# A change to a kernel

A Trainium2 kernel in raw Bass. Each change is traced through the code before it is run; then its result is given, and at the end why.

## The inputs

From the reference program:

~~~python
kernel_name = 'mk_early_fusion_d1_tok_img1024_r4_0dfabd'
~~~

The reference program's inputs, by name, type and shape:

~~~text
x: float32 [16, 3, 128, 128]
txt: float32 [16, 77, 256]
L0_tok_ln1_g: float32 [768]
L0_tok_ln1_b: float32 [768]
L0_tok_W: float32 [256, 768]
L0_tok_b: float32 [256]
L0_tok_ln2_g: float32 [256]
L0_tok_ln2_b: float32 [256]
L0_attn_wq: float32 [256, 256]
L0_attn_bq: float32 [256]
L0_attn_wk: float32 [256, 256]
L0_attn_bk: float32 [256]
L0_attn_wv: float32 [256, 256]
L0_attn_bv: float32 [256]
L0_attn_wp: float32 [256, 256]
L0_attn_bp: float32 [256]
L0_ffn_W1: float32 [8, 256, 512]
L0_ffn_b1: float32 [8, 512]
L0_ffn_W3: float32 [8, 256, 512]
L0_ffn_b3: float32 [8, 512]
L0_ffn_W2: float32 [8, 512, 256]
L0_ffn_b2: float32 [8, 256]
L0_ffn_Wg: float32 [256, 8]
L0_ffn_bg: float32 [8]
L0_ffn_Wf: float32 [256, 256]
L0_ffn_bf: float32 [256]
~~~

## The kernel

This version passes the check below. Parts that the changes do not touch are left out, as marked.

~~~python
import concourse.bass as bass
from concourse import mybir
from contextlib import ExitStack
from collections import namedtuple
import math
Step = namedtuple("Step", "j half quarter z x")
def early_fusion_block(nc, A, out):
    fp32 = mybir.dt.float32
    bf16 = mybir.dt.bfloat16
    fp16 = mybir.dt.float16
    ALU = mybir.AluOpType
    ACT = mybir.ActivationFunctionType
    AX = mybir.AxisListType
    P = 128
    B = 16
    C, PS = 3, 16
    G = 8
    IMG = G * G
    TXT = 77
    T = IMG + TXT
    TL = T - P
    N = B * T
    D = 256
    KD = D // P
    H, HD = 16, 16
    E, HID = 8, 512
    MH = HID // P
    NI = G
    NT = NI + (TXT + 7) // 8
    LAST = TXT - 8 * (NT - NI - 1)
    NP = NT * P
    EPS = 1e-5
    BIG = -1e30
    SCALE = HD ** -0.5
    FC = C * PS * PS // P
    QG = [(0, 0, 8), (0, 8, 8), (1, 0, 6), (1, 6, 5), (1, 11, 5), (2, 0, 16)]
    PART = [(0, IMG), (IMG, T - LAST), (T - LAST, T)]
    SROWS = 3 * HD
    TS = 160
    NS = 4
    WM = KD * HID
    WE = 2 * KD * HID + MH * D
# ... lines 43 to 48 stand in the diff
        part, b0, n = g
        return v.rearrange("p (b t) -> p b t", t=T)[:, b0:b0 + n, PART[part][0]:PART[part][1]]
    def tile_cols(v, g):
        part, b0, n = g
        if part == 0:
            return v[:, 0:NI * P].rearrange("p (w b hh) -> p b hh w", w=NI, b=B)[:, b0:b0 + n]
        if part == 1:
            return v[:, NI * P:(NT - 1) * P].rearrange("p (j b t) -> p b j t", b=B, t=8)[:, b0:b0 + n]
        o = (NT - 1) * P
        return v[:, o + LAST * b0:o + LAST * (b0 + n)].rearrange("p (b t) -> p b t", t=LAST)
    def tile_order(v, b, part):
        if part == 0:
            return v[:, :, 0:NI * P].rearrange("p k (w c) -> p k w c", c=P)[:, :, :, 8 * b:8 * b + 8].rearrange(
                "p k w hh -> p k hh w")
        if part == 1:
            return v[:, :, NI * P:(NT - 1) * P].rearrange("p k (j c) -> p k j c", c=P)[:, :, :, 8 * b:8 * b + 8]
        o = (NT - 1) * P + LAST * b
        return v[:, :, o:o + LAST]
    def dram_tile(v, i):
        if i < NI:
            return v[:, i:IMG:G, :]
        a = IMG + 8 * (i - NI)
        return v[:, a:min(a + 8, T), :]
# ... lines 72 to 74 left out
    v_dram = nc.dram_tensor("v_scratch", (B, T, 2 * H * (HD + 1)), fp16, kind="Internal").ap()
    ctx = ExitStack()
    with ctx:
        def sb(name, shape, dt=fp32):
            return ctx.enter_context(nc.sbuf_tensor(name, shape, dt))
        def sem(name):
            return ctx.enter_context(nc.semaphore(name))
        ident = sb("ident", [P, P])
        identb = sb("identb", [P, P], bf16)
        identh = sb("identh", [P, P], fp16)
        mask_q = sb("mask_q", [P, P], bf16)
        mask_k = sb("mask_k", [P, P], bf16)
        mask_l = sb("mask_l", [32, T], bf16)
        tri = sb("tri", [P, E, E])
        ones = sb("ones", [P, P])
        onesb = sb("onesb", [P, P], bf16)
        before = sb("before", [P, P], bf16)
# ... lines 92 to 112 left out
        img = shared_a.rearrange("p (c y x) -> p c y x", c=C, y=PS)
        qk = shared_b.bitcast(fp16).rearrange("p (w s n) -> p w s n", w=4, s=2)
        xnT = shared_c[:, :].rearrange("p (k n) -> p k n", k=KD)
# ... lines 116 to 124 left out
        crow = shared_c[:, 0:D]
        lnraw = shared_c[0:4, D:D + C * P]
        NB = 6
        bqkv_raw = shared_c[0:NB, 1024:1024 + P]
# ... lines 129 to 134 left out
        rows = spare[:, 0:4 * D].rearrange("p (r d) -> p r d", d=D)
        BTOK, G2, B2 = range(3)
        rows_h = sb("rows_h", [P, 2, D])
        BP, BF = range(2)
        bg_row = sb("bg_row", [P, E])
        wqkv = spare[:, 4 * D:10 * D].rearrange("p (w k d) -> p w k d", w=3, k=KD)
# ... lines 141 to 143 left out
        st = sb("st", [P, NT, 3, 6])
        mv = sb("mv", [P, NT, 2])
        ve = sb("ve", [P, NT])
        sd = sb("sd", [P, NT])
        rstd = sb("rstd", [P, NT])
        xn = sb("xn", [P, 2, D])
        vt = spare[:, 10 * D:10 * D + 2 * H * (HD + 1)].bitcast(fp16).rearrange("p (b s h d) -> p b s h d", b=2, s=2, h=H)
# ... lines 151 to 223 left out
        jge = attended[:, 0:NST * E].rearrange("p (j e) -> p j e", e=E)
        jcol = pl_words[:, 0:8 * NST].rearrange("p (r j) -> p r j", j=NST)
        src_i = sb("src_i", [P, NST], i32)
        dst_i = sb("dst_i", [P, NST], i32)
        tab = sb("tab", [1, NST], i32)
# ... lines 229 to 246 stand in the diff
        d_u = sem("u_ready"); d_sl = sem("s_lo"); d_sT = sem("sT_copied"); d_y = sem("y_ready")
        d_mt = sem("mixed_ready"); d_o = sem("o_ready")
        a_wt = sem("wT_copied"); a_sd = sem("std_ready"); a_tT = sem("patchT_copied"); a_xT = sem("xnT_copied")
        a_hi = sem("qk_hi"); a_vh = sem("v_hi"); a_ph = sem("exp_hi"); a_ex = sem("exp_done"); a_aT = sem("attnT_copied"); a_wh = sem("w_hi")
        a_x2 = sem("x2f_copied"); a_x2h = sem("x2_hi"); a_ge = sem("gate_exp"); a_xh = sem("x_hi"); a_t3 = sem("h3_copied")
        a_s = sem("silu_done"); a_sh = sem("s_hi"); a_b = sem("biases_copied"); a_m = sem("first_weighed"); a_fT = sem("mixT_copied")
        p_wt = sem("wT_done"); p_cr = sem("crow_done"); p_tT = sem("patchT_done"); p_emb = sem("embed_done")
        p_xT = sem("xnT_done"); p_v = sem("v_done"); p_qk = sem("qk_done"); p_S = sem("S_done"); p_St = sem("St_done")
        p_mT = sem("mT_done"); p_pv = sem("pv_done"); p_aT = sem("attnT_done"); p_pj = sem("proj_done")
# ... lines 256 to 262 stand in the diff
        def step(j):
            return Step(j, j // 2, j // 4, j % 2, j % 4)
        def shifted_step(t, n):
            return Step(t.j + n, t.half + (t.z + n) // 2, t.quarter + (t.x + n) // 4, (t.z + n) % 2, (t.x + n) % 4)
        def over_tiles(eng, body):
# ... lines 268 to 282 left out
        def _(sp):
            sp.dma_start(wtok[:, :, :], A["L0_tok_W"].rearrange("(m p) f -> p m f", p=P)).then_inc(s_ws, 16)
            for c in range(C):
                sp.dma_start(shared_a[:, 2048 * c:2048 * (c + 1)],
                             A["x"][:, c, :, :].rearrange("b (hh y) x -> b hh (y x)", y=PS)).then_inc(s_img, 16)
            sp.wait_ge(d_h0, 1)
            for j in range(NT - NI):
                i = NI + j
                sp.dma_start(h[0:tile_rows(i), i, :], A["txt"][:, 8 * j:min(8 * j + 8, TXT), :]).then_inc(s_txt, 16)
# ... lines 292 to 301 stand in the diff
                    sp.dma_start(qk_dram[w // 2, k, P * (w % 2):P * (w % 2) + P, :], qk[:, w, k, :]).then_inc(s_qkout, 16)
            sp.wait_ge(s_vout[0], 16 * (NT // 2))
            sp.wait_ge(s_vout[1], 16 * (NT // 2))
            sp.wait_ge(s_qkout, 16 * 8)
            sp.wait_ge(c_br, 4)
            def load_stack(b):
                z = b % NS
                if b >= NS:
                    sp.wait_ge(p_pv, b - NS + 1)
                t0 = b * T
                for w, dst, parts in ((0, Qs, (0, 1, 0)), (1, Ks, (0, 0, 1))):
                    for r, s in enumerate(parts):
                        sp.dma_start(stack(dst, b, HD * (r + 1), slice(0, H), slice(0, T), HD * r),
                                     qk_dram[w, s, :, t0:t0 + T].rearrange("(h d) t -> d h t", d=HD)
                                     ).then_inc(s_stack[z], 16)
                sp.dma_start(Vm[:, z, :, :, :].rearrange("p s h d -> p (s h d)"), v_dram[b, 0:P, :]).then_inc(s_stack[z], 16)
                sp.dma_start(Vl[:, z, :, :, :].rearrange("p s h d -> p (s h d)"), v_dram[b, P:T, :]).then_inc(s_stack[z], 16)
            def load_mrow(b):
                sp.wait_ge(d_mT, b + 1)
                sp.dma_start(stack(Qs, b, SROWS + 2, slice(0, H), slice(0, T), SROWS), mT[:, b % 2, :]).then_inc(s_mrow[b % 2], 16)
# ... lines 322 to 329 left out
            sp.wait_ge(d_pl, 5 * B)
            sp.dma_start(wf[:, :, :], A["L0_ffn_Wf"].rearrange("(k p) n -> p k n", p=P)).then_inc(s_wf, 16)
            for g, (t0, n) in enumerate(GG):
                sp.wait_ge(d_x2l, g + 1)
                sp.dma_start(x2_dram[P * t0:P * (t0 + n), :].rearrange("(t p) n -> p t n", p=P),
                             x2hl[:, t0:t0 + n, :, :].rearrange("p t s d -> p t (s d)")).then_inc(s_x2, 16)
            sp.wait_ge(d_y, NST)
            sp.wait_ge(s_y[0], 16 * ((NST + 1) // 2))
            sp.wait_ge(s_y[1], 16 * (NST // 2))
            for g, (t0, n) in enumerate(GG):
                full = n if t0 + n < NT else n - 1
                for k in range(2):
                    o = NP * k + P * t0
                    sp.dma_start(gy[k][:, t0:t0 + full, :], y_dram[o:o + P * full, :].rearrange("(t p) d -> p t d", p=P)
                                 ).then_inc(s_gy[g], 16)
                    if full < n:
                        o += P * full
                        sp.dma_start(gy[k][0:tile_rows(NT - 1), NT - 1, :], y_dram[o:o + tile_rows(NT - 1), :]).then_inc(s_gy[g], 16)
            for i in range(NT):
                sp.wait_ge(d_o, i + 1)
                sp.dma_start(dram_tile(out, i), ot[0:tile_rows(i), i % 2, :]).then_inc(s_out[i % 2], 16)
            sp.wait_ge(s_out[0], 16 * (NT // 2))
# ... lines 352 to 369 stand in the diff
                nc.gpsimd.memset(t[:, :, :], v)
            nc.gpsimd.memset(vt[:, :, 0, :, :], 1.0)
            nc.gpsimd.memset(vt[:, :, 1, :, :], 0.0)
            nc.gpsimd.memset(pl_words[:, :], 0.0)
            nc.gpsimd.memset(shift[:, :], 10.0 * math.log(2.0))
            o = P + NT
            nc.gpsimd.iota(iota_i[:, 0:P], [[1, P]], base=0, channel_multiplier=0)
# ... lines 377 to 387 stand in the diff
            select(mask_l[:, :], ALU.is_ge, BIG, P, [[-1, T]], 1)
            select(before[:, :], ALU.is_ge, 1.0, 0, [[-1, P]], 1)
            select(tri[:, :, :], ALU.is_gt, 0.0, 0, [[-1, E], [1, E]], 0)
            select(sel[:, :, :], ALU.not_equal, 1.0, 0, [[-1, E], [0, P]], 1)
            select(bmask[:, :], ALU.is_ge, 0.0, 0, [[-TL, H // KD]], 1)
            select(qtmp[:, :, :], ALU.not_equal, 1.0, 0, [[-TL, H // KD], [-1, TL]], 1)
# ... lines 394 to 400 stand in the diff
            nc.gpsimd.tensor_copy(jh[:, :], jv)
            nc.gpsimd.tensor_scalar(place[:, 0, :], jv[:, 0:NT], 1.0, 1.0, ALU.mult, ALU.add)
# ... lines 403 to 411 stand in the diff
            pool.wait_ge(c_br, 1)
            nc.gpsimd.tensor_copy(brow[32:32 + E, :], braw[32:32 + E, :]).then_inc(c_br, 1)
            pool.wait_ge(c_br, 2)
            nc.gpsimd.tensor_tensor(brow[32:32 + E, :], braw[32:32 + E, :], brow[32:32 + E, :], ALU.subtract).then_inc(c_br, 1)
            pool.wait_ge(c_br, 3)
            pool.wait_ge(p_emb, NI)
            nc.gpsimd.memset(Qs, 0.0)
            nc.gpsimd.memset(Ks, 1.0).then_inc(c_br, 1)
            pool.wait_ge(d_xn, NT)
            pool.wait_ge(d_bp, 1)
            nc.gpsimd.tensor_tensor(h[:, :, :], h[:, :, :], rows_h[:, BP:BP + 1, :].to_broadcast([P, NT, D]), ALU.add).then_inc(c_hb, 1)
            def load_w(u):
                w = A["L0_ffn_W" + "132"[u % 3]][u // 3].rearrange("(k p) n -> p k n", p=P)
# ... lines 425 to 427 left out
            for u in range(3 * E):
                pool.wait_ge(a_wh, u + 1)
                o = WM * (u % 3)
                nc.gpsimd.tensor_tensor(wres[:, 1, u // 3, o:o + WM], stage[:, u % 2, :], wres[:, 0, u // 3, o:o + WM],
                                        ALU.subtract).then_inc(c_w, 1)
# ... lines 433 to 443 left out
            nc.gpsimd.tensor_tensor(h[:, :, :], h[:, :, :], rows_h[:, BF:BF + 1, :].to_broadcast([P, NT, D]), ALU.add).then_inc(c_hf, 1)
            for j in range(NST):
                if j + NX < NST:
                    pool.wait_ge(p_X, j + 1)
                    gather(j + NX)
                pool.wait_ge(d_y, j + 1)
                pool.indirect_dma_start(out=y_dram[:, :], out_offset=bass.IndirectOffsetOnAxis(ap=dst_i[:, j:j + 1], axis=0),
# ... lines 451 to 488 stand in the diff
                nc.scalar.activation(flat_cols(qk[:, w, 0, :], g), qk_bank(u), ACT.Identity,
                                     bias=bqk[:, w:w + 1]).then_inc(a_hi, 1)
            def keep_attended(b):
                act.wait_ge(p_aT, b + 1)
                o = bank(7, KD * T).rearrange("p (k t) -> p k t", k=KD)
                nc.scalar.copy(tile_order(aT, b, 0), o[:, :, 0:IMG].rearrange("p k (hh w) -> p k hh w", w=G))
                nc.scalar.copy(tile_order(aT, b, 1), o[:, :, IMG:T - LAST].rearrange("p k (j t) -> p k j t", t=8))
                nc.scalar.copy(tile_order(aT, b, 2), o[:, :, T - LAST:T]).then_inc(a_aT, 1)
            for b in range(B):
                for hf in range(2):
                    act.wait_ge(p_St, 3 * b + hf + 1)
                    for q in range(2):
                        if 4 * b + 2 * hf >= 2:
                            act.wait_ge(d_pl, 5 * b + 2 * hf + q - 1 if hf else 5 * b - 2 + q)
                        nc.scalar.activation(pm[q], bank(2 + q), ACT.Exp, bias=shift[:, 0:1], scale=SCALE).then_inc(a_ex, 1)
                    if b and not hf:
                        act.wait_ge(p_pv, b)
                    for q in range(2):
                        act.wait_ge(a_ex, 5 * b + 2 * hf + q + 1)
                        nc.scalar.copy(pw[:, 0, HQ * (2 * hf + q):HQ * (2 * hf + q + 1), :].rearrange("p h q -> p (h q)"), pm[q]
                                       ).then_inc(a_ph, 1)
                act.wait_ge(p_St, 3 * b + 3)
                if b:
                    act.wait_ge(d_pl, 5 * b)
# ... lines 513 to 516 left out
                nc.scalar.copy(plw[:, 0, :, :, :].rearrange("p k h q -> p (k h q)"), pl_words[:, :]).then_inc(a_ph, 1)
                if b:
                    keep_attended(b - 1)
                for u in range(3 * b // 2, 3 * (b + 1) // 2):
                    act.wait_ge(s_we[u % 2], 16 * (u // 2 + 1))
# ... lines 522 to 528 stand in the diff
                if i >= 2:
                    act.wait_ge(p_lg, i - 1)
                nc.scalar.copy(x2f[:, i % 2, :, :].rearrange("p k n -> p (k n)"), bank(2 + i % 2, D)).then_inc(a_x2, 1)
                if i % 6 == 3:
                    t0, n = GG[i // 6]
                    act.wait_ge(d_x2, t0 + n)
                    nc.scalar.copy(x2hl[:, t0:t0 + n, 0, :], xn2[:, t0:t0 + n, :]).then_inc(a_x2h, 1)
# ... lines 536 to 543 left out
            def take_x(t):
                act.wait_ge(p_X, t.j + 1)
                at_least(act, p_H1, t.j - 1)
                nc.scalar.copy(xt[:, t.z, :, :, :].rearrange("p s k n -> p (s k n)"), bank(3, D).bitcast(fp16)).then_inc(a_xh, 1)
            def expert(t):
                act.wait_ge(p_H3, t.j + 1)
                at_least(act, d_u, t.j)
                nc.scalar.copy(t3, bank(0)).then_inc(a_t3, 1)
# ... lines 552 to 558 left out
                nc.scalar.copy(sh[:, t.z, :], ss[:, t.z, :]).then_inc(a_sh, 1)
            take_x(step(0))
            over_tiles(act, expert)
            def weigh_first(i):
# ... lines 563 to 565 left out
                m = tile_rows(i)
# ... lines 567 to 569 left out
            for i in range(NT):
# ... lines 571 to 573 left out
                m = tile_rows(i)
                nc.scalar.copy(fT[:, i % 2, :, 0:m], bank(i % 2, D).rearrange("p (k n) -> p k n", k=KD)[:, :, 0:m]).then_inc(a_fT, 1)
# ... lines 576 to 578 left out
        def _(dve):
            V = nc.vector
            steps = [0]
            def link(ins):
                steps[0] += 1
# ... lines 584 to 660 stand in the diff
                if b and part == 0:
                    dve.wait_ge(d_mc, b)
                if part < 2:
                    V.reduce_max(mx[:, 0, 8 * part:8 * part + 8], ps[:, 0:1024].rearrange("p (h k) -> p h k", h=8), AX.X
                                 ).then_inc(d_mx, 1)
                    return
                dve.wait_ge(d_mx, 2 * b + 2)
                V.reduce_max(mxl[:, 0:3], bank(0, 3 * T).rearrange("p (h k) -> p h k", h=3), AX.X)
                link(V.reduce_max(mxl[:, 3:4], bank(1, T), AX.X))
                link(V.tensor_tensor(mx[:, 1, :].rearrange("p (a j) -> p a j", j=4), mxl[:, :].unsqueeze(2).to_broadcast([P, 4, 4]),
                                     jmask[:, :].unsqueeze(1).to_broadcast([P, 4, 4]), ALU.mult))
                if b:
                    dve.wait_ge(p_mT, b)
                link(V.tensor_scalar(mall[:, :, 0, :], mx[:, :, :], -1.0, None, ALU.mult))
                V.scalar_tensor_tensor(out=mall[:, :, 1, :], in0=mx[:, :, :], scalar=-1.0, in1=mall[:, :, 0, :],
                                       op0=ALU.mult, op1=ALU.subtract).then_inc(d_mc, 1)
# ... lines 677 to 680 left out
            def normalise(b):
                dve.wait_ge(p_pv, b + 1)
                main = bank(5, H * (HD + 1)).rearrange("p (h d) -> p h d", h=H)
                rest = bank(6, H * (HD + 1))[0:QR, :].rearrange("p (k h d) -> p k h d", k=KD, d=HD + 1)
                V.reciprocal(rd[:, :], main[:, :, HD])
                link(V.reciprocal(rdl[0:QR, :], rest[:, :, 0, HD]))
                if b:
                    dve.wait_ge(p_aT, b)
                V.tensor_tensor(at[:, :, :], main[:, :, 0:HD], rd[:, :].unsqueeze(2).to_broadcast([P, H, HD]), ALU.mult)
                for k in range(KD):
                    last = V.scalar_tensor_tensor(out=atl[0:QR, k, :].rearrange("p (h d) -> p h d", d=HD), in0=rest[:, k, :, 0:HD],
                                                  scalar=rdl[0:QR, k:k + 1],
                                                  in1=bmask[0:QR, :].unsqueeze(2).to_broadcast([QR, H // KD, HD]),
                                                  op0=ALU.mult, op1=ALU.mult)
                last.then_inc(d_at, 1)
            def exp_lo(b, u):
                dve.wait_ge(a_ph, 5 * b + u + 1)
                if u < 4:
                    hs = slice(HQ * u, HQ * (u + 1))
                    V.tensor_tensor(pw[:, 1, hs, :].rearrange("p h q -> p (h q)"), pm[u % 2],
                                    pw[:, 0, hs, :].rearrange("p h q -> p (h q)"), ALU.subtract).then_inc(d_pl, 1)
                else:
                    V.tensor_tensor(plw[:, 1, :, :, :].rearrange("p k h q -> p (k h q)"), pl_words[:, :],
                                    plw[:, 0, :, :, :].rearrange("p k h q -> p (k h q)"), ALU.subtract).then_inc(d_pl, 1)
            dve.wait_ge(c_const, 1)
# ... lines 706 to 708 left out
            for b in range(B):
# ... lines 710 to 715 left out
                exp_lo(b, 0)
                exp_lo(b, 1)
                if b + 1 < B:
                    maxima(b + 1, 2)
                for u in range(2, 5):
                    exp_lo(b, u)
            normalise(B - 1)
            dve.wait_ge(c_hb, 1)
            for i in range(NT):
                dve.wait_ge(p_pj, i + 1)
                r = tile_rows(i)
# ... lines 727 to 733 stand in the diff
            V.memset(tally[:, 0, :], 0.0).then_inc(d_, 1)
            steps[0] += 1
            for g, (t0, n) in enumerate(GG):
                t1 = t0 + n
# ... lines 738 to 740 left out
                link(V.tensor_tensor(ln, bank(4 + g % 2, n * E).rearrange("p (t e) -> p t e", e=E),
                                     bg_row[:, :].unsqueeze(1).to_broadcast([P, n, E]), ALU.add))
                link(V.reduce_max(gn, ln, AX.X))
                V.tensor_tensor(ln, ln, gn.unsqueeze(2).to_broadcast([P, n, E]), ALU.subtract).then_inc(d_lg, 1)
                dve.wait_ge(a_x2h, g + 1)
                V.tensor_tensor(x2hl[:, t0:t1, 1, :], xn2[:, t0:t1, :], x2hl[:, t0:t1, 0, :], ALU.subtract).then_inc(d_x2l, 1)
                dve.wait_ge(a_ge, g + 1)
                link(V.reduce_sum(gn, ln, AX.X))
                link(V.reciprocal(gn, gn))
                link(V.tensor_tensor(ln, ln, gn.unsqueeze(2).to_broadcast([P, n, E]), ALU.mult))
                this = ln.unsqueeze(3).to_broadcast([P, n, E, E])
                other = ln.unsqueeze(2).to_broadcast([P, n, E, E])
                V.tensor_tensor(cmp1[:, :, :, :], other, this, ALU.is_gt)
                link(V.tensor_tensor(cmp2[:, :, :, :], other, this, ALU.is_equal))
                link(V.tensor_tensor(cmp2[:, :, :, :], cmp2[:, :, :, :], tri[:, :, :].unsqueeze(1).to_broadcast([P, n, E, E]), ALU.mult))
                link(V.tensor_tensor(cmp1[:, :, :, :], cmp1[:, :, :, :], cmp2[:, :, :, :], ALU.add))
                link(V.reduce_sum(rk[:, t0:t1, :], cmp1[:, :, :, :], AX.X))
                link(V.tensor_scalar(chosen[:, t0:t1, :], rk[:, t0:t1, :], 2.0, None, ALU.is_lt))
                for i in range(t0 + 1, min(t1 + 1, NT)):
                    link(V.tensor_tensor(tally[:, i, :], tally[:, i - 1, :], chosen[:, i - 1, :], ALU.add))
# ... lines 761 to 763 left out
            link(V.tensor_tensor(more[:, :, :], counts.unsqueeze(2).to_broadcast([P, E, NT]),
                                 tv.unsqueeze(1).to_broadcast([P, E, NT]), ALU.is_gt))
            link(V.reduce_sum(tiles_of[:, :], more[:, :, :], AX.X))
            link(V.tensor_tensor(before_e, tiles_of[:, :].unsqueeze(1).to_broadcast([P, E, E]),
                                 tri[:, :, :].rearrange("p a b -> p b a"), ALU.mult))
# ... lines 769 to 793 left out
            V.tensor_scalar(tile_of[:, :, 1, :], tile_of[:, :, 1, :], pv, None, ALU.mult).then_inc(d_oh, 1)
# ... lines 795 to 811 left out
            link(V.scalar_tensor_tensor(out=jcol[:, 3, :], in0=jcol[:, 0, :], scalar=1.0, in1=empty, op0=ALU.is_lt, op1=ALU.mult))
            V.tensor_tensor(jcol[:, 4, :], jcol[:, 1, :], jcol[:, 2, :], ALU.add)
            link(V.tensor_tensor(jcol[:, 5, :], jcol[:, 1, :], jcol[:, 3, :], ALU.add))
            V.tensor_scalar(src_i[:, :], jcol[:, 4, :], -float(P), 0.0, ALU.add, ALU.max)
            V.tensor_scalar(dst_i[:, :], jcol[:, 5, :], -float(P), None, ALU.add).then_inc(d_xi, 1)
            def split_s(t):
                dve.wait_ge(a_sh, t.j + 1)
                at_least(dve, p_T, t.j - 1)
                V.tensor_tensor(sl[:, t.z, :], ss[:, t.z, :], sh[:, t.z, :], ALU.subtract).then_inc(d_sl, 1)
# ... lines 821 to 824 left out
            def take_y(t):
                dve.wait_ge(p_O, t.j + 1)
                at_least(dve, s_y[t.z], t.half * 16)
                V.tensor_copy(yt[:, t.z, :], bank(4 + t.z, D)).then_inc(d_y, 1)
            def expert(t):
# ... lines 830 to 834 left out
                V.tensor_tensor(uu, bank(1), t3, ALU.mult).then_inc(d_u, 1)
# ... lines 836 to 841 left out
            dve.wait_ge(c_hf, 1)
            def finish(i):
                dve.wait_ge(p_f, i + 1)
                if i >= 2:
# ... lines 846 to 864 stand in the diff
                    off = (f // C) * (C * P) + f % C
                    for m in range(KD):
# ... lines 867 to 879 stand in the diff
            def embed(i):
                pe.wait_ge(a_tT, i + 1)
                if i >= 2:
                    pe.wait_ge(d_emb, i - 1)
                for f in range(FC):
                    ch = f * P
                    last = mm(bank(i % 2, D), tT[:, i % 2, ch:ch + P], wTg[:, f, :], start=(f == 0), stop=(f == FC - 1))
                last.then_inc(p_emb, 1)
            for i in range(NI):
                pe.wait_ge(d_tok, i + 1)
                if i >= 2:
                    pe.wait_ge(a_tT, i - 1)
                for f in range(FC):
                    src = (f % C) * (PS * PS) + (f // C) * P
                    o = 2048 + 1024 * (i % 2) + P * f
                    last = tr(ps[:, o:o + P], tokn[:, i % 2, src:src + P], ident[:, :])
                last.then_inc(p_tT, 1)
                if i:
# ... lines 898 to 923 stand in the diff
            for k in range(KD):
                last = mm(bank(6, D), bv[:, k:k + 1].to_broadcast([P, P]), wp[:, k, :], start=(k == 0), stop=(k == KD - 1))
            last.then_inc(p_bv, 1)
            for u in range(4 * len(QG)):
# ... lines 928 to 931 left out
                if u >= 4:
                    pe.wait_ge(d_lo, u - 3)
                for k in range(KD):
                    last = mm(o, wqkv[:, w // 2, k, P * (w % 2):P * (w % 2) + P], tile_cols(xnT[:, k, :], g),
                              start=(k == 0), stop=(k == KD - 1))
                last.then_inc(p_qk, 1)
            def scores(b, part):
# ... lines 939 to 941 left out
                if part:
                    pe.wait_ge(d_mx, 2 * b + part)
                elif b:
                    pe.wait_ge(d_mc, b)
                else:
                    pe.wait_ge(d_lo, 4 * len(QG))
                if part < 2:
                    for q in range(2):
                        for j in range(4):
                            hd = 8 * part + 4 * q + j
                            mm(bank(q)[:, P * j:P * (j + 1)], stack(Qs, b, SROWS, hd, slice(0, P)), stack(Ks, b, SROWS, hd, slice(0, P)),
                               start=(j == 0), stop=False)
                        last = mm(bank(q), identb[:, :], mask_q[:, :].unsqueeze(1).to_broadcast([P, 4, P]), start=False, stop=True)
                    last.then_inc(p_S, 1)
                    return
                for g, (s0, sn) in enumerate(((0, 3), (3, 1))):
# ... lines 958 to 993 left out
            def maxrows(b):
                pe.wait_ge(d_mc, b + 1)
# ... lines 996 to 999 left out
                mm(o[:, P:T], mall[:, 1, :, :].rearrange("p s h -> p (s h)"), qsel[:, :], start=True, stop=True).then_inc(p_mT, 1)
            def weigh(b):
                z = b % NS
                pe.wait_ge(d_pl, 5 * b + 5)
# ... lines 1004 to 1093 left out
            mm(bank(0, E), onesb[0:m, :], chosen[0:m, NT - 1, :], start=False, stop=True).then_inc(p_cnt, 1)
# ... lines 1095 to 1200 left out
~~~

## The check

Each version is built for the chip and then run in the instruction-level simulator with its race detector on. The run must end, and the outputs must be finite and agree with the reference within bounds. A version can fail by a data race, a semaphore race, a deadlock, NaN or inf, wrong values, a read of memory that it has not written, or a refusal by the build. The simulator fills memory that was never written with NaN and refuses most reads of bytes that still belong to an earlier tile.

## Change 1, to the kernel above

~~~diff
--- before.py
+++ after.py
@@ -43,6 +43,7 @@
     NST = (2 * N + E * (P - 1)) // P
     GG = [(0, 6), (6, 6), (12, 6)]
     QR = H // KD * TL
+    ORDER = list(range(NI, NT)) + list(range(NI))
     def tile_rows(i):
         return P if i < NT - 1 else B * LAST
     def flat_cols(v, g):
@@ -229,18 +230,18 @@
         ps = ctx.enter_context(nc.psum_tensor("ps", [P, 8 * 512], fp32))
         def bank(k, n=512):
             return ps[:, 512 * k:512 * k + n]
-        s_ws = sem("wtok_in"); s_img = sem("image_in"); s_par = sem("params_in"); s_wt2 = sem("weights_in")
+        s_ws = sem("wtok_in"); s_img = sem("image_in"); s_par = sem("params_in"); s_col = sem("columns_in"); s_row = sem("rows_in"); s_wt2 = sem("weights_in")
         s_txt = sem("text_in"); s_wf = sem("wf_in"); s_vout = [sem("v_out0"), sem("v_out1")]; s_qkout = sem("qk_out")
         s_stack = [sem(f"stack_in{z}") for z in range(NS)]; s_mrow = [sem("mrow_in0"), sem("mrow_in1")]
         s_we = [sem("expert_w_in0"), sem("expert_w_in1")]; s_out = [sem("out_done0"), sem("out_done1")]
         s_x2 = sem("x2_out"); s_xg = [sem(f"xg_in{z}") for z in range(NX)]; s_y = [sem("y_out0"), sem("y_out1")]
         s_gy = [sem(f"outputs_in{g}") for g in range(3)]
-        c_const = sem("consts_ready"); c_i0 = sem("consts_step"); c_hb = sem("h_plus_bp"); c_hf = sem("h_plus_bf")
+        c_const = sem("consts_ready"); c_id = sem("ident_ready"); c_i0 = sem("consts_step"); c_hb = sem("h_plus_bp"); c_hf = sem("h_plus_bf")
         c_w = sem("w_split"); c_br = sem("brow_step")
         d_ = sem("vector_steps"); d_h0 = sem("h_tail_zeroed")
         d_ve = sem("var_ready"); d_wg = sem("wT_scaled"); d_crow = sem("crow_ready")
         d_tok = sem("patch_normed"); d_emb = sem("embed_taken"); d_xn = sem("xn_ready"); d_v = sem("v_ready")
-        d_lo = sem("qk_lo"); d_pl = sem("exp_lo"); d_bp = sem("bp_ready"); d_mx = sem("max_taken"); d_mc = sem("max_rows_split")
+        d_lo = sem("qk_lo"); d_pl = sem("exp_lo"); d_bp = sem("bp_ready"); d_g = sem("image_scaled"); d_mx = sem("max_taken"); d_mc = sem("max_rows_split")
         d_mT = sem("mT_ready"); d_at = sem("attn_normed"); d_pr = sem("proj_added"); d_x2 = sem("xn2_ready")
         d_lg = sem("logits_shifted"); d_ch = sem("choice_ready"); d_x2l = sem("x2_lo")
         d_tab = sem("table_ready"); d_oh = sem("pairs_marked"); d_xi = sem("rows_known")
@@ -256,7 +257,7 @@
         p_x2 = sem("x2T_done"); p_lg = sem("logits_done"); p_inv = sem("slots_inverted"); p_cnt = sem("counts_done")
         p_X = sem("xT_done"); p_H3 = sem("h3_done"); p_H1 = sem("h1_done"); p_T = sem("sT_done"); p_O = sem("y_done")
         p_b = sem("biasT_done"); p_bv = sem("bvWp_done"); p_fT = sem("mixT_done"); p_f = sem("final_done")
-        NPAR = 17
+        NPAR = 9
         def at_least(eng, s, n):
             if not (isinstance(n, int) and n <= 0):
                 eng.wait_ge(s, n)
@@ -292,10 +293,10 @@
             for w, name in enumerate(("wq", "wk", "wv", "wp")):
                 sp.dma_start(wqkv[:, w, :, :] if w < 3 else wp[:, :, :], A["L0_attn_" + name].rearrange("(k p) n -> p k n", p=P)).then_inc(s_wt2, 16)
             sp.dma_start(wg[:, :, :], A["L0_ffn_Wg"].rearrange("(k p) n -> p k n", p=P)).then_inc(s_wt2, 16)
-            for i in range(NT):
-                sp.wait_ge(d_v, i + 1)
-                sp.dma_start(dram_tile(v_dram, i), vt[0:tile_rows(i), i % 2, :, :, :].rearrange("p s h d -> p (s h d)")
-                             ).then_inc(s_vout[i % 2], 16)
+            for n, i in enumerate(ORDER):
+                sp.wait_ge(d_v, n + 1)
+                sp.dma_start(dram_tile(v_dram, i), vt[0:tile_rows(i), n % 2, :, :, :].rearrange("p s h d -> p (s h d)")
+                             ).then_inc(s_vout[n % 2], 16)
             for w in range(4):
                 sp.wait_ge(d_lo, len(QG) * (w + 1))
                 for k in range(2):
@@ -352,18 +353,17 @@
             sp.wait_ge(s_out[1], 16 * (NT // 2))
         @block.gpsimd
         def _(pool):
-            for k, name in ((BTOK, "L0_tok_b"), (G2, "L0_tok_ln2_g"), (B2, "L0_tok_ln2_b"),
-                            (4 + BP, "L0_attn_bp"), (4 + BF, "L0_ffn_bf")):
-                pool.dma_start(rows[:, k, :] if k < 4 else rows_h[:, k - 4, :], A[name].rearrange("(o n) -> o n", o=1).to_broadcast([P, D])).then_inc(s_par, 16)
+            nc.gpsimd.memset(ident[:, :], 0.0).then_inc(c_i0, 1)
+            pool.wait_ge(c_i0, 1)
+            nc.gpsimd.affine_select(out=ident[:, :], in_=ident[:, :], compare_op=ALU.not_equal, fill=1.0, base=0,
+                                    pattern=[[-1, P]], channel_multiplier=1).then_inc(c_id, 1)
+            for k, name in ((BP, "L0_attn_bp"), (BF, "L0_ffn_bf")):
+                pool.dma_start(rows_h[:, k, :], A[name].rearrange("(o n) -> o n", o=1).to_broadcast([P, D])).then_inc(s_par, 16)
             pool.dma_start(bg_row[:, :], A["L0_ffn_bg"].rearrange("(o n) -> o n", o=1).to_broadcast([P, E])).then_inc(s_par, 16)
-            for w, name in enumerate(("L0_tok_ln1_g", "L0_tok_ln1_b")):
-                pool.dma_start(lnraw[2 * w:2 * w + 2, :], A[name].rearrange("(hf n) -> hf n", hf=2)).then_inc(s_par, 16)
-            for w, name in enumerate(("L0_attn_bq", "L0_attn_bk", "L0_attn_bv")):
-                pool.dma_start(bqkv_raw[2 * w:2 * w + 2, :], A[name].rearrange("(m p) -> m p", p=P)).then_inc(s_par, 16)
             for p0 in (0, 32):
                 for name, o, n in (("b1", 0, HID), ("b3", HID, HID), ("b2", 2 * HID, D)):
                     pool.dma_start(braw[p0:p0 + E, o:o + n], A["L0_ffn_" + name]).then_inc(s_par, 16)
-            for t, v in ((ident, 0.0), (identb, 0.0), (identh, 0.0), (mask_q, 0.0), (mask_k, 0.0), (mask_l, 0.0), (ones, 1.0),
+            for t, v in ((identb, 0.0), (identh, 0.0), (mask_q, 0.0), (mask_k, 0.0), (mask_l, 0.0), (ones, 1.0),
                          (onesb, 1.0), (before, 0.0), (jmask, 1.0), (qsel, 0.0), (bmask, 1.0), (brow, 0.0)):
                 nc.gpsimd.memset(t[:, :], v)
             for t, v in ((tri, 1.0), (sel, 0.0), (qtmp, 0.0)):
@@ -377,11 +377,11 @@
             nc.gpsimd.iota(iota_i[:, P:o], [[P, NT]], base=0, channel_multiplier=0)
             nc.gpsimd.iota(iota_i[:, o:o + NST], [[P, NST]], base=2 * NP + P, channel_multiplier=1)
             nc.gpsimd.iota(iota_i[:, o + NST:o + 2 * NST], [[0, NST]], base=0, channel_multiplier=1).then_inc(c_i0, 1)
-            pool.wait_ge(c_i0, 1)
+            pool.wait_ge(c_i0, 2)
             def select(t, op, fill, base, pattern, cm):
                 return nc.gpsimd.affine_select(out=t, in_=t, compare_op=op, fill=fill, base=base, pattern=pattern,
                                                channel_multiplier=cm)
-            for m in (ident, identb, identh):
+            for m in (identb, identh):
                 select(m[:, :], ALU.not_equal, 1.0, 0, [[-1, P]], 1)
             select(mask_q[:, :], ALU.is_ge, BIG, 0, [[-1, P]], 1)
             select(mask_k[:, :], ALU.is_ge, BIG, 0, [[1, P]], -1)
@@ -394,7 +394,7 @@
             select(jmask[:, :], ALU.is_ge, 0.0, 0, [[-32, 4]], 1)
             select(qsel[:, :], ALU.not_equal, 1.0, 0, [[-1, TL]], 1)
             nc.gpsimd.tensor_copy(iota_f[:, :], iota_i[:, :]).then_inc(c_i0, 1)
-            pool.wait_ge(c_i0, 2)
+            pool.wait_ge(c_i0, 3)
             select(sel[:, :, :], ALU.not_equal, 1.0, -32, [[-1, E], [0, P]], 1)
             select(bmask[:, :], ALU.is_ge, 0.0, TL - 1, [[TL, H // KD]], -1)
             nc.gpsimd.tensor_copy(posv[:, :], iota_f[:, 0:P])
@@ -403,9 +403,9 @@
             nc.gpsimd.tensor_scalar(place[:, 1, :], jv[:, 0:NT], 1.0, 1.0 + NT, ALU.mult, ALU.add)
             select(jmask[:, :], ALU.is_ge, 0.0, 31, [[32, 4]], -1)
             select(qsel[:, :], ALU.not_equal, 1.0, -32, [[-1, TL]], 1).then_inc(c_i0, 1)
-            pool.wait_ge(c_i0, 3)
+            pool.wait_ge(c_i0, 4)
             select(qsel[:, :], ALU.not_equal, 1.0, -64, [[-1, TL]], 1).then_inc(c_i0, 1)
-            pool.wait_ge(c_i0, 4)
+            pool.wait_ge(c_i0, 5)
             select(qsel[:, :], ALU.not_equal, 1.0, -96, [[-1, TL]], 1).then_inc(c_const, 1)
             pool.wait_ge(s_par, 16 * NPAR)
             nc.gpsimd.tensor_copy(brow[0:E, :], braw[0:E, :]).then_inc(c_br, 1)
@@ -451,38 +451,49 @@
                                         in_=yt[:, j % 2, :], in_offset=None).then_inc(s_y[j % 2], 16)
         @block.scalar
         def _(act):
+            for w, name in enumerate(("L0_tok_ln1_g", "L0_tok_ln1_b")):
+                act.dma_start(lnraw[2 * w:2 * w + 2, :], A[name].rearrange("(hf n) -> hf n", hf=2)).then_inc(s_col, 16)
+            for w, name in enumerate(("L0_attn_bq", "L0_attn_bk", "L0_attn_bv")):
+                act.dma_start(bqkv_raw[2 * w:2 * w + 2, :], A[name].rearrange("(m p) -> m p", p=P)).then_inc(s_col, 16)
+            for k, name in ((BTOK, "L0_tok_b"), (G2, "L0_tok_ln2_g"), (B2, "L0_tok_ln2_b")):
+                act.dma_start(rows[:, k, :], A[name].rearrange("(o n) -> o n", o=1).to_broadcast([P, D])).then_inc(s_row, 16)
             for g in range(3):
                 act.wait_ge(p_wt, g + 1)
                 nc.scalar.copy(wT[:, 2 * g:2 * g + 2, :].rearrange("p a b -> p (a b)"), bank(g)).then_inc(a_wt, 1)
             act.wait_ge(p_b, 1)
             nc.scalar.copy(cols[:, :], bank(3)[:, 256:256 + NB + 4 * C]).then_inc(a_b, 1)
-            act.wait_ge(d_ve, 1)
-            nc.scalar.activation(sd[:, 0:NI], ve[:, 0:NI], ACT.Sqrt).then_inc(a_sd, 1)
+            for k, (lo, hi) in enumerate(((0, 2), (2, NI))):
+                act.wait_ge(d_ve, k + 1)
+                nc.scalar.activation(sd[:, lo:hi], ve[:, lo:hi], ACT.Sqrt).then_inc(a_sd, 1)
             for i in range(NI):
+                if i == 3:
+                    act.wait_ge(d_ve, 3)
+                    nc.scalar.activation(sd[:, NI:NT], ve[:, NI:NT], ACT.Sqrt).then_inc(a_sd, 1)
                 act.wait_ge(p_tT, i + 1)
                 if i >= 2:
                     act.wait_ge(p_emb, i - 1)
                 nc.scalar.copy(tT[:, i % 2, :], ps[:, 2048 + 1024 * (i % 2):2048 + 1024 * (i % 2) + FC * P]).then_inc(a_tT, 1)
-            act.wait_ge(d_ve, 2)
-            nc.scalar.activation(sd[:, 0:NI], ve[:, 0:NI], ACT.Sqrt).then_inc(a_sd, 1)
-            act.wait_ge(d_ve, 3)
-            nc.scalar.activation(sd[:, :], ve[:, :], ACT.Sqrt).then_inc(a_sd, 1)
-            def values_hi(i):
-                act.wait_ge(p_v, i + 1)
-                if i >= 2:
-                    act.wait_ge(s_vout[i % 2], 16 * (i // 2))
-                m = tile_rows(i)
-                nc.scalar.copy(vt[0:m, i % 2, 0, :, 0:HD], bank(6 + i % 2, D)[0:m, :].rearrange("p (h d) -> p h d", h=H)).then_inc(a_vh, 1)
+            def values_hi(n):
+                act.wait_ge(p_v, n + 1)
+                if n >= 2:
+                    act.wait_ge(s_vout[n % 2], 16 * (n // 2))
+                m = tile_rows(ORDER[n])
+                nc.scalar.copy(vt[0:m, n % 2, 0, :, 0:HD], bank(6 + n % 2, D)[0:m, :].rearrange("p (h d) -> p h d", h=H)).then_inc(a_vh, 1)
             act.wait_ge(c_const, 1)
-            for i in range(NT):
-                act.wait_ge(p_xT, i + 1)
+            for n, i in enumerate(ORDER):
+                if n == 2:
+                    act.wait_ge(d_ve, 4)
+                    nc.scalar.activation(sd[:, 0:NI], ve[:, 0:NI], ACT.Sqrt).then_inc(a_sd, 1)
+                if n == 6:
+                    act.wait_ge(d_ve, 5)
+                    nc.scalar.activation(sd[:, 0:NI], ve[:, 0:NI], ACT.Sqrt).then_inc(a_sd, 1)
+                act.wait_ge(p_xT, n + 1)
                 r = tile_rows(i)
-                nc.scalar.copy(xnT[:, :, P * i:P * i + r], bank(4 + i % 2, D).rearrange("p (k t) -> p k t", k=KD)[:, :, 0:r]
+                nc.scalar.copy(xnT[:, :, P * i:P * i + r], bank(4 + n % 2, D).rearrange("p (k t) -> p k t", k=KD)[:, :, 0:r]
                                ).then_inc(a_xT, 1)
-                if i:
-                    values_hi(i - 1)
+                if n:
+                    values_hi(n - 1)
             values_hi(NT - 1)
-            act.wait_ge(s_par, 16 * NPAR)
             for u in range(4 * len(QG)):
                 w, g = u // len(QG), QG[u % len(QG)]
                 act.wait_ge(p_qk, u + 1)
@@ -522,7 +533,7 @@
                     o = WM * (u % 3)
                     nc.scalar.copy(wres[:, 0, u // 3, o:o + WM], stage[:, u % 2, :]).then_inc(a_wh, 1)
             keep_attended(B - 1)
-            act.wait_ge(d_ve, 4)
+            act.wait_ge(d_ve, 6)
             nc.scalar.activation(sd[:, :], ve[:, :], ACT.Sqrt).then_inc(a_sd, 1)
             for i in range(NT):
                 act.wait_ge(p_x2, i + 1)
@@ -584,77 +595,108 @@
                 ins.then_inc(d_, 1)
                 dve.wait_ge(d_, steps[0])
             V.memset(h[:, NT - 1, :], 0.0).then_inc(d_h0, 1)
-            dve.wait_ge(s_img, 16 * C)
-            for i in range(NI):
-                for c in range(C):
-                    last = V.bn_stats(st[:, i, c, :], img[:, c, :, PS * i:PS * (i + 1)])
-            link(last)
-            for i in range(NI):
-                last = V.bn_aggr(mv[:, i, :], st[:, i, :, :].rearrange("p a b -> p (a b)"))
-            link(last)
-            V.tensor_scalar(ve[:, 0:NI], mv[:, 0:NI, 1], EPS, None, ALU.add).then_inc(d_ve, 1)
-            dve.wait_ge(s_par, 16 * NPAR)
             dve.wait_ge(a_wt, 3)
             dve.wait_ge(a_b, 1)
             for f in range(FC):
                 V.tensor_scalar(wTb[:, f, :], wT[:, f, :], ln1(f, 1), None, ALU.mult).then_inc(d_wg, 1)
                 V.tensor_scalar(wTg[:, f, :], wT[:, f, :], ln1(f, 0), None, ALU.mult).then_inc(d_wg, 1)
-            dve.wait_ge(a_sd, 1)
-            link(V.reciprocal(rstd[:, 0:NI], sd[:, 0:NI]))
             dve.wait_ge(p_cr, 1)
+            dve.wait_ge(s_row, 16 * 3)
             link(V.tensor_tensor(crow[:, :], bank(3, D), rows[:, BTOK, :], ALU.add))
-            def take_embed(i):
-                dve.wait_ge(p_emb, i + 1)
-                link(V.tensor_tensor(h[:, i, :], bank(i % 2, D), crow[:, :], ALU.add))
-                last = V.bn_stats(st[:, i, 0, :], h[:, i, :])
-                last.then_inc(d_emb, 1)
-            for i in range(NI):
+            dve.wait_ge(s_img, 16 * C)
+            def patch_stats(lo, hi, wait):
+                for i in range(lo, hi):
+                    for c in range(C):
+                        last = V.bn_stats(st[:, i, c, :], img[:, c, :, PS * i:PS * (i + 1)])
+                link(last)
+                for i in range(lo, hi):
+                    last = V.bn_aggr(mv[:, i, :], st[:, i, :, :].rearrange("p a b -> p (a b)"))
+                link(last)
+                V.tensor_scalar(ve[:, lo:hi], mv[:, lo:hi, 1], EPS, None, ALU.add).then_inc(d_ve, 1)
+                dve.wait_ge(a_sd, wait)
+                link(V.reciprocal(rstd[:, lo:hi], sd[:, lo:hi]))
+            def patch_norm(i):
                 if i >= 2:
                     dve.wait_ge(p_tT, i - 1)
                 V.tensor_scalar(tokn[:, i % 2, :].rearrange("p (c y x) -> p c y x", c=C, y=PS),
                                 img[:, :, :, PS * i:PS * (i + 1)],
                                 mv[:, i, 0:1], rstd[:, i:i + 1], ALU.subtract, ALU.mult).then_inc(d_tok, 1)
-                if i:
-                    take_embed(i - 1)
-            take_embed(NI - 1)
-            def norm_stats(lo, hi, wait):
+            def take_embed(i):
+                dve.wait_ge(p_emb, i + 1)
+                link(V.tensor_tensor(h[:, i, :], bank(i % 2, D), crow[:, :], ALU.add))
+                V.bn_stats(st[:, i, 0, :], h[:, i, :]).then_inc(d_emb, 1)
+            def norm_begin(lo, hi):
                 for i in range(lo, hi):
                     last = V.bn_aggr(mv[:, i, :], st[:, i, 0, :])
                 link(last)
                 V.tensor_scalar(ve[:, lo:hi], mv[:, lo:hi, 1], EPS, None, ALU.add).then_inc(d_ve, 1)
+            def norm_end(lo, hi, wait):
                 dve.wait_ge(a_sd, wait)
                 link(V.reciprocal(rstd[:, lo:hi], sd[:, lo:hi]))
-            dve.wait_ge(d_emb, NI)
-            norm_stats(0, NI, 2)
+            patch_stats(0, 2, 1)
+            patch_norm(0)
+            patch_norm(1)
+            patch_stats(2, NI, 2)
+            dve.wait_ge(s_txt, 16 * (NT - NI))
             for i in range(NI):
-                last = V.tensor_scalar(h[:, i, :], h[:, i, :], mv[:, i, 0:1], rstd[:, i:i + 1], ALU.subtract, ALU.mult)
-            link(last)
-            link(V.tensor_tensor(h[:, 0:NI, :], h[:, 0:NI, :], rows[:, G2:G2 + 1, :].to_broadcast([P, NI, D]), ALU.mult))
-            link(V.tensor_tensor(h[:, 0:NI, :], h[:, 0:NI, :], rows[:, B2:B2 + 1, :].to_broadcast([P, NI, D]), ALU.add))
-            dve.wait_ge(s_txt, 16 * (NT - NI))
-            for i in range(NT):
-                last = V.bn_stats(st[:, i, 0, :], h[:, i, :])
-            link(last)
-            norm_stats(0, NT, 3)
-            def take_v(i):
-                dve.wait_ge(a_vh, i + 1)
-                m = tile_rows(i)
-                V.tensor_tensor(vt[0:m, i % 2, 1, :, 0:HD], bank(6 + i % 2, D)[0:m, :].rearrange("p (h d) -> p h d", h=H),
-                                vt[0:m, i % 2, 0, :, 0:HD], ALU.subtract).then_inc(d_v, 1)
-            for i in range(NT):
-                if i >= 2:
-                    dve.wait_ge(p_xT, i - 1)
-                V.tensor_scalar(xn[:, i % 2, :], h[:, i, :], mv[:, i, 0:1], rstd[:, i:i + 1],
+                if i + 2 < NI:
+                    patch_norm(i + 2)
+                if i == 1:
+                    for j in range(NI, NT):
+                        last = V.bn_stats(st[:, j, 0, :], h[:, j, :])
+                    link(last)
+                    norm_begin(NI, NT)
+                if i == 2:
+                    norm_end(NI, NT, 3)
+                take_embed(i)
+            def take_v(n):
+                dve.wait_ge(a_vh, n + 1)
+                m = tile_rows(ORDER[n])
+                V.tensor_tensor(vt[0:m, n % 2, 1, :, 0:HD], bank(6 + n % 2, D)[0:m, :].rearrange("p (h d) -> p h d", h=H),
+                                vt[0:m, n % 2, 0, :, 0:HD], ALU.subtract).then_inc(d_v, 1)
+            def block_norm(n):
+                i = ORDER[n]
+                if n >= 2:
+                    dve.wait_ge(p_xT, n - 1)
+                V.tensor_scalar(xn[:, n % 2, :], h[:, i, :], mv[:, i, 0:1], rstd[:, i:i + 1],
                                 ALU.subtract, ALU.mult).then_inc(d_xn, 1)
-                if i:
-                    take_v(i - 1)
-            take_v(NT - 1)
+            def image_norms(n):
+                if n == 0:
+                    dve.wait_ge(d_emb, NI)
+                    norm_begin(0, NI)
+                if n == 1:
+                    norm_end(0, NI, 4)
+                    for i in range(NI):
+                        last = V.tensor_scalar(h[:, i, :], h[:, i, :], mv[:, i, 0:1], rstd[:, i:i + 1], ALU.subtract, ALU.mult)
+                    link(last)
+                half = slice(0, NI // 2) if n % 2 == 0 else slice(NI // 2, NI)
+                if n in (2, 3):
+                    V.tensor_tensor(h[:, half, :], h[:, half, :], rows[:, G2:G2 + 1, :].to_broadcast([P, NI // 2, D]), ALU.mult).then_inc(d_g, 1)
+                if n in (4, 5):
+                    dve.wait_ge(d_g, 2)
+                    V.tensor_tensor(h[:, half, :], h[:, half, :], rows[:, B2:B2 + 1, :].to_broadcast([P, NI // 2, D]), ALU.add).then_inc(d_g, 1)
+                if n == 5:
+                    dve.wait_ge(d_g, 4)
+                    for i in range(NI):
+                        last = V.bn_stats(st[:, i, 0, :], h[:, i, :])
+                    link(last)
+                    norm_begin(0, NI)
+                if n == 6:
+                    norm_end(0, NI, 5)
+            block_norm(0)
+            block_norm(1)
+            for n in range(NT):
+                if n + 2 < NT:
+                    block_norm(n + 2)
+                image_norms(n)
+                take_v(n)
             for u in range(4 * len(QG)):
                 w, g = u // len(QG), QG[u % len(QG)]
                 dve.wait_ge(a_hi, u + 1)
                 V.scalar_tensor_tensor(out=flat_cols(qk[:, w, 1, :], g), in0=qk_bank(u), scalar=bqk[:, w:w + 1],
                                        in1=flat_cols(qk[:, w, 0, :], g), op0=ALU.add, op1=ALU.subtract).then_inc(d_lo, 1)
             dve.wait_ge(p_bv, 1)
+            dve.wait_ge(s_par, 16 * NPAR)
             V.tensor_tensor(rows_h[:, BP, :], bank(6, D), rows_h[:, BP, :], ALU.add).then_inc(d_bp, 1)
             def maxima(b, part):
                 dve.wait_ge(p_S, 3 * b + part + 1)
@@ -727,7 +769,8 @@
                 link(V.tensor_tensor(h[0:r, i, :], bank(i % 2, D)[0:r, :], h[0:r, i, :], ALU.add))
                 V.bn_stats(st[:, i, 0, :], h[:, i, :]).then_inc(d_pr, 1)
             dve.wait_ge(d_pr, NT)
-            norm_stats(0, NT, 4)
+            norm_begin(0, NT)
+            norm_end(0, NT, 6)
             for i in range(NT):
                 V.tensor_scalar(xn2[:, i, :], h[:, i, :], mv[:, i, 0:1], rstd[:, i:i + 1],
                                 ALU.subtract, ALU.mult).then_inc(d_x2, 1)
@@ -846,19 +889,22 @@
                     dve.wait_ge(s_out[i % 2], 16 * (i // 2))
                 m = tile_rows(i)
                 V.tensor_tensor(ot[0:m, i % 2, :], bank(2 + i % 2, D)[0:m, :], h[0:m, i, :], ALU.add).then_inc(d_o, 1)
-            for i in range(NT):
+            def weigh_second(i):
                 m = tile_rows(i)
                 dve.wait_ge(a_m, i + 1)
                 V.scalar_tensor_tensor(out=mt[0:m, i % 2, :], in0=gy[1][0:m, i, :], scalar=gate[0:m, 1, i:i + 1],
                                        in1=mt[0:m, i % 2, :], op0=ALU.mult, op1=ALU.add).then_inc(d_mt, 1)
-                if i:
-                    finish(i - 1)
-            finish(NT - 1)
+            weigh_second(0)
+            weigh_second(1)
+            for i in range(NT):
+                if i + 2 < NT:
+                    weigh_second(i + 2)
+                finish(i)
         @block.tensor
         def _(pe):
             mm = nc.tensor.matmul
             tr = nc.tensor.transpose
-            pe.wait_ge(c_const, 1)
+            pe.wait_ge(c_id, 1)
             pe.wait_ge(s_ws, 16)
             for g in range(3):
                 for f in (2 * g, 2 * g + 1):
@@ -867,13 +913,14 @@
                         last = tr(bank(g)[:, D * (f % 2) + P * m:D * (f % 2) + P * (m + 1)],
                                   wtok[:, m, off:off + C * (P - 1) + 1:C], ident[:, :])
                 last.then_inc(p_wt, 1)
-            pe.wait_ge(s_par, 16 * NPAR)
+            pe.wait_ge(s_col, 16 * 5)
             tr(bank(3)[:, 256:256 + NB], bqkv_raw, ident[0:NB, 0:NB])
             for c in range(C):
                 o = 256 + NB + 4 * c
                 last = tr(bank(3)[:, o:o + 4], lnraw[:, c:c + C * (P - 1) + 1:C], ident[0:4, 0:4])
             last.then_inc(p_b, 1)
             pe.wait_ge(d_wg, 2 * FC)
+            pe.wait_ge(c_const, 1)
             for f in range(FC):
                 last = mm(bank(3, D), ones[:, :], wTb[:, f, :], start=(f == 0), stop=(f == FC - 1))
             last.then_inc(p_cr, 1)
@@ -898,26 +945,26 @@
                     embed(i - 1)
             embed(NI - 1)
             pe.wait_ge(s_wt2, 16 * 5)
-            def values(i):
-                pe.wait_ge(a_xT, i + 1)
-                if i >= 2:
-                    pe.wait_ge(d_v, i - 1)
+            def values(n):
+                i = ORDER[n]
+                pe.wait_ge(a_xT, n + 1)
+                if n >= 2:
+                    pe.wait_ge(d_v, n - 1)
                 r = tile_rows(i)
                 for k in range(KD):
-                    last = mm(bank(6 + i % 2, D)[0:r, :], xnT[:, k, P * i:P * i + r], wqkv[:, 2, k, :],
+                    last = mm(bank(6 + n % 2, D)[0:r, :], xnT[:, k, P * i:P * i + r], wqkv[:, 2, k, :],
                               start=(k == 0), stop=(k == KD - 1))
                 last.then_inc(p_v, 1)
-            for i in range(NT):
-                pe.wait_ge(d_xn, i + 1)
-                if i >= 2:
-                    pe.wait_ge(a_xT, i - 1)
-                else:
-                    pe.wait_ge(a_tT, NI)
+            pe.wait_ge(a_tT, NI)
+            for n in range(NT):
+                pe.wait_ge(d_xn, n + 1)
+                if n >= 2:
+                    pe.wait_ge(a_xT, n - 1)
                 for k in range(KD):
-                    last = tr(bank(4 + i % 2)[:, P * k:P * (k + 1)], xn[:, i % 2, P * k:P * (k + 1)], ident[:, :])
+                    last = tr(bank(4 + n % 2)[:, P * k:P * (k + 1)], xn[:, n % 2, P * k:P * (k + 1)], ident[:, :])
                 last.then_inc(p_xT, 1)
-                if i:
-                    values(i - 1)
+                if n:
+                    values(n - 1)
             values(NT - 1)
             pe.wait_ge(d_v, NT - 1)
             pe.wait_ge(a_b, 1)
~~~

### Trace

1. Hunks in order.
 - `ORDER` = [8..17, 0..7], 18 entries.
 - New semaphores `s_col`, `s_row`, `c_id`, `d_g`; `NPAR` 17 to 9.
 - SP v_dram stores: slot and semaphore by n, tile by `ORDER[n]`.
 - Pool: `ident` built first, eight loads leave, `c_i0` waits shift by one.
 - ACT: eight DMAs, split Sqrts, `values_hi(n)`, xnT copies in ORDER, `s_par` wait dropped.
 - DVE: stats in parts, text statistics inside the embed loop, image norm pieces between text tiles, `s_par` wait moved.
 - The post-attention norm uses waits `a_sd` 6 and `d_ve` 6.
 - DVE tail: `weigh_second` runs two ahead of `finish`.
 - PE: starts on `c_id`, later `s_col` and `c_const`; values and transposes by n, banks 4-7.

2. Load counts. Pool now issues 2 (`BP`, `BF`) + 1 (`bg_row`) + 2*3 (braw) = 9, which equals `NPAR`. `s_col` gets 2 + 3 = 5 and PE waits `16 * 5`; `s_row` gets 3 and DVE waits `16 * 3`. Each wait is for the full total, so the Trainium skill's warning about intermediate counts of DMAs sharing a semaphore is met. ACT is an HWDGE issuer and these are plain copies.

3. Who reads parameters after the moves? `lnraw` and `bqkv_raw` are read by PE after `s_col`. `rows` BTOK, G2 and B2 are read by DVE after `s_row`. `rows_h[:, BP]` and later `bg_row` are read by DVE after the moved `s_par` wait, which stands just before the BP add. BF is read by Pool, which still waits `s_par` before `brow`. ACT's `bias=bqk` comes from small columns whose definition is left out; `cols` is filled under `a_b`, and DVE waits `a_b` before any `d_ve` that ACT then waits on, so it does not need `s_par`.

4. Pool constants. `memset(ident)` gives `c_i0` 1, the affine_select waits on it and gives `c_id`. The last iota gives 2 and `wait_ge(c_i0, 2)` precedes the selects; then 3, 4, 5 match the later increments. PE transposes with `ident` after `c_id`; the first matmul with `ones` follows the new `c_const` wait. Could the early wT copies now race a Pool memset through an alias? The definition of wT is left out; the printed memset targets ahead of Pool's `p_emb` wait (`vt` at spare 10D on, `pl_words`, own tiles) show no overlap with it.

5. Patch stage, by hand. DVE passes `a_wt`, `a_b`, makes the 12 scalings, PE forms crow, DVE adds it under a link. `patch_stats(0, 2, 1)` gives `d_ve` 1; ACT is at that wait and gives `a_sd` 1. `patch_norm(0)` and `(1)` give `d_tok` 2, then `patch_stats(2, NI, 2)` gives `d_ve` 2; ACT takes it before its tT loop, so `a_sd` 2 depends on no PE work.
 Loop i=0: `patch_norm(2)` waits `p_tT` 1; `take_embed(0)` waits `p_emb` 1, reached after PE transposes tile 1 and ACT's first copy. i=1: `patch_norm(3)` waits `p_tT` 2, then text stats give `d_ve` 3.
 ACT needs that at its i == 3, before which it needs only `p_tT` 3 and `p_emb` 1; both exist. i=2: `norm_end` waits `a_sd` 3, which ACT gives. `take_embed(2)` needs `p_emb` 3, for which PE needs `d_tok` 4 and `a_tT` 3: present. i=7: no patch_norm left, `p_emb` 8 follows ACT's last copy. No cycle.

6. Same-buffer hazards there. `tokn[:, i % 2]` is rewritten after `p_tT` >= i-1, so tile i-2 is transposed. `take_embed` writes `st[:, i, 0, :]` after the linked bn_aggr of all patches. Text columns 8..17 of st, mv, ve, sd and rstd are disjoint from 0..7. The text `h` tile 17 was zeroed before SP loaded (`d_h0`), and DVE waits `s_txt`, so its 48 spare rows are zero rather than NaN.

7. Does xnT overwrite crow, lnraw or bqkv_raw in `shared_c` while live? The first copy goes to column 1024, where bqkv_raw was. It waits `p_xT` 1, hence `d_xn` 1, which DVE issues after `take_embed(7)`; all reads of crow are linked and both raw blocks were transposed before `p_b`. That closes it.

8. Block stage. DVE does block_norm 0 and 1, then for n=0: block_norm(2) on `p_xT` 1, `norm_begin(0, NI)` after `d_emb` 8, giving `d_ve` 4, then `take_v(0)` on `a_vh` 1. ACT n=1 runs `values_hi(0)` on `p_v` 1, which PE gives after its n=1 transpose. ACT n=2 takes `d_ve` 4, gives `a_sd` 4. DVE n=1 waits block_norm(3) on `p_xT` 2, then `a_sd` 4: available. `take_v(1)` needs `a_vh` 2, after ACT n=2: available.
 DVE n=5 gives `d_ve` 5 before `take_v(5)`. ACT at n=6 waits for it, having needed `p_v` 5 and older stores only. block_norm(7) needs `p_xT` 6, for which PE needs `a_xT` 4. DVE n=6 then gets `a_sd` 5. Image tile 0 first appears at block_norm(10), at n=8, after the new `rstd`. At n=15 block_norm(17) is the last; n=16 and 17 only take v.

9. Values inside the image norm. First normalisation is linked at n=1 with mv and rstd of pass one. n=2, 3 multiply halves (`d_g` 2), n=4, 5 add after `d_g` 2, and bn_stats waits `d_g` 4. Halves are 0-3 on even n, 4-7 on odd n: each half gets both. mv and ve are overwritten at n=5, after `a_sd` 4 was waited and the reads linked. Text rows are not touched. Order of the arithmetic matches the removed code.

10. PSUM and vt reuse by n. Bank 4+n%2 is rewritten after `a_xT` n-1, bank 6+n%2 after `d_v` n-1; the first use follows `a_tT` 8. ACT's and DVE's reads of one bank are ordered by `a_vh`. vt slot n%2 waits `s_vout[n % 2]` 16*(n//2): n=2 needs 16, from store 0; n=17 needs 128, from stores 1..15. Tile 17 falls at n=9 with 80 rows in all of `values`, `values_hi`, `take_v` and the store. PE's closing `d_v` NT-1 frees n=16, bank 6, as before. Pool's `h` add waits `d_xn` 18, after all image norms.

11. `d_ve` totals: 1, 2, 3, 4, 5, then `norm_begin(0, NT)` 6; ACT waits 6, `a_sd` 6. All agree.

12. Tail. `weigh_second(2)` precedes `finish(0)` and waits `a_m` 3. ACT's `weigh_first` order is left out. It must reuse mt slot 0 after PE has read it; that needs `d_mt` 1, given by `weigh_second(0)`. DVE has issued 0 and 1 by then. `finish(i)` gates `ot` and bank 2+i%2 only; PE's work for tile i+2's mix needs older outputs. The printed lines show no circular wait, and DVE writes mt only after `a_m`.

13. Weighing: every count and reuse traced closes; the unseen parts include the alias of wT and the ACT tail. The riskiest new access is the xnT text write into `shared_c`, closed by `act.wait_ge(p_xT, n + 1)` behind `d_xn`. The likeliest trouble otherwise would be a data race through a hidden alias. The forecast is a pass.

Verdict before the run: it passes the check (chance of passing: 87 in 100).

### Result

The version passed the check.

## Why change 1 passed

A near version deadlocked:

~~~text
DeadlockException: Deadlock detected!
simulate(): machine quiescent with 46 timeline(s) still parked — deadlock:
  core 0 I-1981: parked on SemWait { wait: SyncWait { sync_type: semaphore, id: 192, ant_name: Some("embed_done"), wait_mode: sem_ge_imm, wait_value: Some(1), wait_reg: None }, receive_overhead_ns: 7 }
  core 0 I-3436: parked on SemWait { wait: SyncWait { sync_type: semaphore, id: 171, ant_name: Some("patchT_copied"), wait_mode: sem_ge_imm, wait_value: Some(1), wait_reg: None }, receive_overhead_ns: 29 }
[cut]
~~~

From that version to this one:

~~~diff
--- before.py
+++ after.py
@@ -463,8 +463,11 @@
             act.wait_ge(p_b, 1)
             nc.scalar.copy(cols[:, :], bank(3)[:, 256:256 + NB + 4 * C]).then_inc(a_b, 1)
-            for k, (lo, hi) in enumerate(((0, 2), (2, NI), (NI, NT))):
+            for k, (lo, hi) in enumerate(((0, 2), (2, NI))):
                 act.wait_ge(d_ve, k + 1)
                 nc.scalar.activation(sd[:, lo:hi], ve[:, lo:hi], ACT.Sqrt).then_inc(a_sd, 1)
             for i in range(NI):
+                if i == 3:
+                    act.wait_ge(d_ve, 3)
+                    nc.scalar.activation(sd[:, NI:NT], ve[:, NI:NT], ACT.Sqrt).then_inc(a_sd, 1)
                 act.wait_ge(p_tT, i + 1)
                 if i >= 2:
@@ -694,4 +697,5 @@
                                        in1=flat_cols(qk[:, w, 0, :], g), op0=ALU.add, op1=ALU.subtract).then_inc(d_lo, 1)
             dve.wait_ge(p_bv, 1)
+            dve.wait_ge(s_par, 16 * NPAR)
             V.tensor_tensor(rows_h[:, BP, :], bank(6, D), rows_h[:, BP, :], ALU.add).then_inc(d_bp, 1)
             def maxima(b, part):
~~~

The place most easily broken is the text Sqrt on ACT. DVE produces its input, the third `d_ve`, in `norm_begin(NI, NT)` at `i == 1`, which follows `take_embed(0)`. That call waits `p_emb` 1. PE's `embed(0)` waits `a_tT` 1, which ACT's first tT copy gives.

In this version ACT reaches `act.wait_ge(d_ve, 3)` only under `if i == 3:`, after three copies, so `a_tT` is already 3. `p_emb` 1 follows, `take_embed(0)` returns and `d_ve` reaches 3. DVE's `norm_end(NI, NT, 3)` at `i == 2` then gets `a_sd` 3.

The near version kept `(NI, NT)` in the loop before the copies. ACT would wait for `d_ve` 3 with no tT copy made, while DVE waits `p_emb` 1 and PE waits `a_tT` 1: a closed cycle. The message prints two of these waits, `embed_done` at 1 and `patchT_copied` at 1; ACT's own wait falls in the cut part, so its share is likely, from the code.

The rule comes from the code: an in-order queue must not wait on a count that depends on its own later increment. The other differing line, `dve.wait_ge(s_par, 16 * NPAR)`, orders the BP load before its read by DVE; its absence alone is not run.

On a chip. No chip run of this version is shown, and a pass in the simulator leaves that open.

The trace in hindsight. The forecast was right. Step 5 decided it: it places `d_ve` 3 at DVE's i=1 and ACT's wait "at its i == 3", after the copies.

Two wordings are false, neither harmful. Step 5: "`a_sd` 2 depends on no PE work"; DVE first passes `a_wt` 3 and `p_cr` 1, which rest on PE, so only patch transposes and embeds are excluded. Step 8: "having needed `p_v` 5 and older stores only"; ACT at n=5 also waited `p_xT` 6, fed by block_norm(5) at n=3.

Step 3's `bqk`, step 4's wT alias and step 12's `weigh_first` order rest on left-out lines. The pass settles those doubts for the simulator only.

To carry over. When a statistic is moved into a software-pipelined loop, place the other engine's wait for it after that engine's own increments that the producer needs before it gives the statistic, by walking the first trips across all three queues.
